# A change to a kernel

A Trainium2 kernel in raw Bass. Each change is traced through the code before it is run; then its result is given, and at the end why.

## The inputs

From the reference program:

~~~python
kernel_name = 'mk_hybrid_d2_jaxref_r8_a5ae06'
~~~

The reference program's inputs, by name, type and shape:

~~~text
L0_attn_a_x: float32 [4, 1024, 128]
L0_attn_a_w_qkv: float32 [128, 384]
L0_attn_a_w_out: float32 [128, 128]
L0_attn_a_b_out: float32 [128]
L0_attn_b_Wq: float32 [128, 128]
L0_attn_b_bq: float32 [128]
L0_attn_b_Wk: float32 [128, 128]
L0_attn_b_bk: float32 [128]
L0_attn_b_Wv: float32 [128, 128]
L0_attn_b_bv: float32 [128]
L0_attn_b_Wo: float32 [128, 128]
L0_attn_b_bo: float32 [128]
L0_attn_b_decay_params: float32 [16, 2]
L0_attn_b_mix_weights: float32 [16, 2]
L0_ffn_router_w: float32 [128, 8]
L0_ffn_w_in: float32 [8, 128, 128]
L0_ffn_b_in: float32 [8, 128]
L0_ffn_w_out: float32 [8, 128, 128]
L0_ffn_b_out: float32 [8, 128]
L1_attn_a_Wqkv: float32 [384, 128]
L1_attn_a_bqkv: float32 [384]
L1_attn_a_Wgate: float32 [128, 128]
L1_attn_a_bgate: float32 [128]
L1_attn_a_Wout: float32 [128, 128]
L1_attn_a_bout: float32 [128]
L1_attn_a_pos_bias: float32 [68, 16]
L1_attn_a_offsets: int32 [68]
L1_attn_b_qw: float32 [128, 128]
L1_attn_b_kw: float32 [128, 128]
L1_attn_b_vw: float32 [128, 128]
L1_attn_b_ow: float32 [128, 128]
L1_ffn_router_w: float32 [128, 8]
L1_ffn_w1: float32 [8, 128, 128]
L1_ffn_w2: float32 [8, 128, 128]
L1_ffn_shared_gate_up: float32 [128, 256]
L1_ffn_shared_down: float32 [128, 128]
L1_ffn_shared_gate_w: float32 [128, 1]
~~~

## The kernel

This version passes the check below. Parts that the changes do not touch are left out, as marked.

~~~python
import concourse.bass as bass
from concourse import mybir
from contextlib import ExitStack
fp32 = mybir.dt.float32
bf16 = mybir.dt.bfloat16
i32 = mybir.dt.int32
ALU = mybir.AluOpType
ACT = mybir.ActivationFunctionType
AX = mybir.AxisListType
B, T, D = 4, 1024, 128
H, HD = 16, 8
E = 8
P = 128
TILES = B * T // P
TPB = T // P
CH = 512
TPC = CH // P
NCH = B * T // CH
G, GH = 4, 4
PARTS = 3
# ... lines 21 to 34 left out
        self.sem, self.base = sem, 1
# ... lines 36 to 39 left out
def hybrid_program(nc, t, out):
    ctx = ExitStack()
    with ctx:
        used = {}
        def sb(name, shape, dt=fp32, where=ctx):
            used[name] = used.get(name, 0) + 1
            name += f"_{used[name]}" if used[name] > 1 else ""
            return where.enter_context(nc.sbuf_tensor(name, shape, dt))
# ... lines 48 to 50 left out
        def sig(name):
            if name not in signals:
                signals[name] = Signal(ctx.enter_context(nc.semaphore(name)))
                nc.sync.sem_inc(signals[name].sem, 1)
            return signals[name]
# ... lines 56 to 62 left out
        bank = [ctx.enter_context(nc.psum_tensor(f"bank{i}", [P, CH], fp32)) for i in range(8)]
# ... lines 64 to 83 left out
        def prologue():
            W = T + 127
            with ExitStack() as mem:
# ... lines 87 to 115 left out
                loaded, filled, three_set = sig("pro_loaded"), sig("pro_filled"), sig("pro_three_set")
# ... lines 117 to 127 left out
                def _(sp):
                    for dst, src in ((x_sb[:, 0:TILES, :], t["x"].rearrange("(n p) f -> p n f", p=P)),
# ... lines 130 to 136 left out
                        sp.dma_start(dst, src).then_inc(loaded.sem, 16)
# ... lines 138 to 149 left out
                def _(pool):
                    nc.gpsimd.memset(three[:], 1.0).then_inc(three_set.sem, 1)
                    nc.gpsimd.memset(V_sb[:], 1.0).then_inc(filled.sem, 1)
                    nc.gpsimd.memset(x_sb[:, TILES:TILES + TPC, :], 0.0).then_inc(filled.sem, 1)
                    nc.gpsimd.memset(meanvar[:, TILES:TILES + TPC, :], 0.0).then_inc(filled.sem, 1)
                    nc.gpsimd.memset(rstd[:, TILES:TILES + TPC], 1.0).then_inc(filled.sem, 1)
                    nc.gpsimd.memset(eps[:], EPS).then_inc(filled.sem, 1)
                @block.vector
                def _(v):
# ... lines 159 to 163 left out
                    v.wait_ge(*loaded(16 * LOADS))
# ... lines 165 to 207 left out
                    nc.vector.tensor_tensor(row_parts[:, 2, :], row_rest[:], row_parts[:, 1, :], ALU.subtract).then_inc(rows_ready.sem, 1)
# ... lines 209 to 221 left out
                def _(pe):
                    pe.wait_ge(*loaded(16 * LOADS))
# ... lines 224 to 274 left out
        def project(cfg):
            rope, biased, gated = cfg["rope"], cfg["biased"], cfg["gated"]
            far = cfg["kind"] == "decay"
            NQ = 4 if rope else 2
            with ExitStack() as mem:
# ... lines 280 to 286 left out
                full = sb("full", [P, 2, CH], where=mem)
# ... lines 288 to 292 left out
                far_full = sb("far_full", [P, 2, CH], where=mem) if far else None
                far_rest = sb("far_rest", [P, 2, CH], where=mem) if far else None
                far_split = sb("far_split", [P, 2, 2, PARTS, 2, CH], bf16, where=mem) if far else None
                far_made, far_hi, far_left, far_mid, far_lo = (sig("pj_far_product"), sig("pj_far_high"), sig("pj_far_rest"),
                                                               sig("pj_far_middle"), sig("pj_far_low"))
                ln = norm_signals()
                loaded, scaled = sig("pj_loaded"), sig("pj_bias_scaled")
# ... lines 300 to 303 left out
                f_ready, hi_ready = sig("pj_float_ready"), sig("pj_high_ready")
                r_ready, mid_ready, lo_ready = sig("pj_rest_ready"), sig("pj_middle_ready"), sig("pj_low_ready")
# ... lines 306 to 314 left out
                def _(sp):
                    sp.dma_start(w[:], cfg["w"].rearrange("p (n f) -> p n f", f=P)).then_inc(loaded.sem, 16)
                    if biased:
                        sp.dma_start(b_qk[:], cfg["b_qk"]).then_inc(loaded.sem, 16)
                        sp.dma_start(b_v[:], cfg["b_v"].partition_broadcast(P)).then_inc(loaded.sem, 16)
                    if rope:
                        sp.dma_start(turn[:], t["turn"].rearrange("p (n f) -> p n f", f=T)).then_inc(loaded.sem, 16)
                    if far:
                        for g in range(G):
                            sp.dma_start(factor[LN_D * g:LN_D * (g + 1), :, :],
                                         at(far_d, g * (GH * 4 * T), [[0, HD], [4 * T, GH], [1, 4 * T]])).then_inc(loaded.sem, 16)
                    with sp.Fori(0, B) as b:
                        for half in range(2):
# ... lines 328 to 334 left out
                            for n, dst in enumerate((q6_d, k6_d) if far else ()):
                                sp.wait_ge(*far_lo(8 * b + 4 * half + 2 * n + 2))
                                for g in range(G):
                                    sp.dma_start(
                                        at(dst, b * (PARTS * 2 * LN_D * T) + (g * B * PARTS * 2 * LN_D * T + half * CH),
                                           [[T, LN_D], [LN_D * T, PARTS * 2], [1, CH]]),
                                        far_split[LN_D * g:LN_D * (g + 1), half, n, :, :, :].rearrange("p a n t -> p (a n) t")).then_inc(stored[half].sem, 16)
# ... lines 342 to 344 left out
                def _(pe):
                    pe.wait_ge(*loaded(16 * nloads))
# ... lines 347 to 369 left out
                def _(act):
                    scalar_statistics(act, ln)
                    def copy_transposed(c, slot):
                        act.wait_ge(*ln["transposed"](c + 1))
                        if not isinstance(c, int):
                            act.wait_ge(*(g_made if gated else v_made)(c - 1))
                        nc.scalar.activation(xTc[:, slot, :], bank[0][:], ACT.Copy).then_inc(ln["copied"].sem, 1)
                    act.wait_ge(*loaded(16 * nloads))
# ... lines 378 to 380 left out
                    with act.Fori(0, B) as b:
                        for half in range(2):
                            c = b * 2 + half
                            copy_transposed(c + 1, 1 - half)
                            for n in range(2):
                                m = 2 * c + n
                                if not rope:
                                    act.wait_ge(*made[n](c + 1))
                                    act.wait_ge(*r_ready(2 * c))
                                    if far:
                                        act.wait_ge(*far_made(4 * c))
                                    if biased:
                                        ins = nc.scalar.activation(full[:, n, :], bank[1 + n][:], ACT.Identity,
                                                                   bias=(b_q[:, 0:1], b_qk[:, 1:2])[n],
                                                                   scale=(SCALE, 1.0)[n])
                                    else:
                                        ins = nc.scalar.activation(full[:, n, :], bank[1 + n][:], ACT.Copy,
# ... lines 398 to 401 left out
                                nc.scalar.activation(split[:, half, n, 0, :], full[:, n, :], ACT.Copy).then_inc(hi_ready.sem, 1)
                            if not biased:
                                act.wait_ge(*v_made(c + 1))
                                for k in range(TPC):
# ... lines 406 to 419 stand in the diff
                                                     bias=b_qk[:, 2:3]).then_inc(g_out.sem, 1)
                @block.vector
                def _(v):
                    vector_statistics(v, ln)
                    v.wait_ge(*loaded(16 * nloads))
# ... lines 425 to 427 left out
                    with v.Fori(0, B) as b:
                        for half in range(2):
# ... lines 430 to 439 left out
                            if biased:
                                v.wait_ge(*v_made(c + 1))
                                for k in range(TPC):
                                    ins = nc.vector.tensor_tensor(v_slot(b, half, k),
                                                                  bank[5][:, k * P:(k + 1) * P].rearrange("p (g h d) -> p g h d", g=G, h=GH),
# ... lines 445 to 468 stand in the diff
                        with pool.Fori(0, B) as b:
                            for half in range(2):
                                c = b * 2 + half
                                for n in range(2):
                                    pool.wait_ge(*turned(2 * c + n + 1))
                                    pool.wait_ge(*r_ready(2 * c))
                                    nc.gpsimd.tensor_tensor(full[:, n, :], direct[:, n, :], partner[:, n, :],
                                                            ALU.add).then_inc(f_ready.sem, 1)
                if far:
                    @block.gpsimd
                    def _(pool):
                        pool.wait_ge(*loaded(16 * nloads))
                        with pool.Fori(0, B) as b:
                            for half in range(2):
                                c = b * 2 + half
                                for k in range(4):
                                    if k % 2 == 0:
                                        pool.wait_ge(*f_ready(2 * c + k // 2 + 1))
                                    pool.wait_ge(*far_left(4 * c + max(0, k - 1)))
                                    nc.gpsimd.tensor_tensor(far_full[:, k % 2, :], full[:, k // 2, :],
                                                            factor[:, k, half * CH:(half + 1) * CH],
                                                            ALU.mult).then_inc(far_made.sem, 1)
            close_norm(ln)
            for s, n in ((far_made, 4 * NCH * far), (far_hi, 4 * NCH * far), (far_left, 4 * NCH * far),
                         (far_mid, 4 * NCH * far), (far_lo, 4 * NCH * far)):
                s.close(n)
            for s, n in ((loaded, 16 * nloads), (scaled, int(biased)), (v_made, NCH), (g_made, NCH * gated),
                         (v_out, NCH), (g_out, NCH * gated), (turned, 2 * NCH * rope), (f_ready, 2 * NCH),
                         (hi_ready, 2 * NCH), (r_ready, 2 * NCH), (mid_ready, 2 * NCH), (lo_ready, 2 * NCH),
                         (stored[0], 16 * NSTORE * B), (stored[1], 16 * NSTORE * B)):
                s.close(n)
            for s in made:
                s.close(NCH)
        def attend(cfg):
            kind = cfg["kind"]
            full = kind == "decay"
            adds = kind == "sparse"
            STEPS = G * B
            def key_tiles(I):
                if full:
                    return [(j % 2 ^ I) * TPC + j // 2 for j in range(TPB)]
                return [0] + [j for j in range(TPC * I, TPC * (I + 1)) if j] + list(range(1, TPC * I))
            units = [(I, j, 0 if full else max(0, P * j - CH * I)) for I in range(T // CH) for j in key_tiles(I)]
            U = len(units)
            far = [full and j // TPC != I for I, j, q0 in units]
            near = [(u, h) for u in range(U) for h in range(GH)
                    if kind != "causal" and not far[u] and not (adds and h == GH - 1)]
            NB = len(near)
            def changed(it, u, h):
                return it * NB + near.index((u, h)) + 1
            chunk_end = [u == U - 1 or units[u + 1][0] != units[u][0] for u in range(U)]
            diagonal = [] if kind != "causal" else [u for u, (I, j, q0) in enumerate(units) if j >= TPC * I]
# ... lines 521 to 527 stand in the diff
                due = sum(wide[:k + 1]) * sum(p[3] for p in parts) / sum(wide)
                while n < NP and sum(p[3] for p in parts[:n + 1]) <= due + 1e-6:
                    n += 1
                slot_end.append(n)
            assert n == NP
            def slot(u, h):
                k = u * GH + h
                return range(slot_end[k - 1] if k else 0, slot_end[k]) if u < UM else range(0)
# ... lines 536 to 540 left out
            MW = TABX if full else T
            with ExitStack() as mem:
                QA = [sb(f"QA{i}", [ROWS + 1, GH, T], bf16, where=mem) for i in range(B)]
                KA = [sb(f"KA{i}", [ROWS + 1, GH, T], bf16, where=mem) for i in range(B)]
                QF = [sb(f"QF{i}", [FAR_ROWS + 1, GH, T], bf16, where=mem) for i in range(2 * full)]
                KF = [sb(f"KF{i}", [FAR_ROWS + 1, GH, T], bf16, where=mem) for i in range(2 * full)]
# ... lines 547 to 560 left out
                far_ready = [sig(f"at_far_operands{i}") for i in range(2)]
                ready = [sig(f"at_operands{i}") for i in range(B)]
                once = sig("at_constants")
                filled = sig("at_filled")
# ... lines 565 to 568 left out
                n_ready, n_turned, n_copied, n_stored = (sig("at_negated"), sig("at_negated_turned"),
# ... lines 570 to 575 left out
                NFAR = PARTS * 2
                NROW = 16 * (1 + full)
# ... lines 578 to 588 left out
                def _(sp):
# ... lines 590 to 599 left out
                    def load_far(g, b):
                        base = step_of(g, b) * (PARTS * 2 * LN_D * T)
                        row = 0
                        for r in range(PARTS):
                            rows = (PARTS - r) * 2 * HD
                            sp.dma_start(QF[b % 2][row:row + rows, :, :], at(q6_d, base, [[GH * T, rows], [1, GH * T]])).then_inc(far_ready[b % 2].sem, 16)
                            sp.dma_start(KF[b % 2][row:row + rows, :, :],
                                         at(k6_d, base + r * (2 * LN_D * T), [[0, PARTS - r], [GH * T, 2 * HD], [1, GH * T]])).then_inc(far_ready[b % 2].sem, 16)
# ... lines 608 to 620 left out
                    def load_tab_e(g):
# ... lines 622 to 627 left out
                        if adds:
                            if not isinstance(g, int) or g > 0:
                                sp.wait_ge(*scores(g * (B * U * GH)))
                                sp.sem_inc(t_seen.sem, 1)
                            sp.dma_start(tab_p[:], at(biasp_t, g * (PARTS * P * T), [[T, P], [P * T, PARTS], [1, T]])).then_inc(tabp.sem, 16)
                    def store_row(b, it):
                        sp.wait_ge(*n_copied(it + 1))
                        sp.dma_start(QA[b][ROWS:ROWS + 1, :, :], nrow[:]).then_inc(n_stored.sem, 16)
                        if full:
                            sp.dma_start(QF[b % 2][FAR_ROWS:FAR_ROWS + 1, :, :], nrow[:]).then_inc(n_stored.sem, 16)
# ... lines 638 to 673 left out
                def _(pe):
# ... lines 675 to 685 left out
                    def values(g, b, u):
                        it = step_of(g, b)
                        I, j, q0 = units[u]
                        pe.wait_ge(*exped((it * U + u + 1) * GH))
# ... lines 690 to 726 left out
                        pe.wait_ge(*ident_made(1))
                    first_scores(0, 0, range(NP))
                    turn_maxima(0)
                    def body(g, b, last):
# ... lines 731 to 739 stand in the diff
                        slots = [(u, h) for u in range(U) for h in range(GH)]
                        LAG = 2
                        if not last:
                            first_scores(ng, nb, range(ahead(-1)))
                        for k, (u, h) in enumerate(slots):
# ... lines 745 to 750 stand in the diff
                                if u > 0:
                                    values(g, b, u - 1)
                                if not last and u == UM:
                                    turn_maxima(it + 1)
                        if full:
                            for k in range(len(slots) - LAG, len(slots)):
                                if not far[slots[k][0]]:
                                    lower_scores(g, b, *slots[k])
                        values(g, b, U - 1)
                    over_steps(pe, body)
                @block.scalar
                def _(act):
                    def copy_row(it):
                        act.wait_ge(*n_turned(it + 1))
                        if not (isinstance(it, int) and it == 0):
                            act.wait_ge(*n_stored(NROW * it))
                        nc.scalar.activation(nrow[:], bank[M_BANKS[0]][0:GH * TPB, 0:P], ACT.Copy).then_inc(n_copied.sem, 1)
                    copy_row(0)
                    def copy_output(it, I):
                        act.wait_ge(*summed(it * U + max(n for n, x in enumerate(units) if x[0] == I) + 1))
                        if not (isinstance(it, int) and it == 0):
                            act.wait_ge(*o_stored[I](it * (16 * GH)))
                        nc.scalar.activation(Ov[:, I, :], bank[O_BANK][:], ACT.Copy).then_inc(o_out.sem, 1)
                    def body(g, b, last):
                        it = step_of(g, b)
                        for u in range(U):
                            I, j, q0 = units[u]
                            for h in range(GH):
                                n = (it * U + u) * GH + h
                                if (u, h) in near:
                                    act.wait_ge(*(lowered if full else biased)(changed(it, u, h)))
                                else:
                                    act.wait_ge(*scores(n + 1))
                                if h == 0 and b + u > 0:
                                    act.wait_ge(*summed(it * U + u - 1))
                                elif h == 0:
                                    act.wait_ge(*summed(it * U))
# ... lines 788 to 796 left out
                def _(v):
                    nc.vector.memset(mx[:], NEG * 1e8)
                    nc.vector.memset(bank[O_BANK][:], 0.0).then_inc(filled.sem, 1)
                    v.wait_ge(*filled(1))
# ... lines 801 to 826 left out
                    def body(g, b, last):
# ... lines 828 to 831 left out
                        for u in range(U):
                            I, j, q0 = units[u]
                            c0 = CH * I + q0 - P * j + (CH - P if full else 0)
                            for h in range(GH):
                                if b == 0 and (u, h) in near[0:GH - adds]:
                                    v.wait_ge(*tabe[h](g * 16 + 16))
                                if (u, h) in near:
                                    v.wait_ge(*scores((it * U + u) * GH + h + 1))
                                    s = bank[S_BANKS[h]][:, 0:CH - q0]
                                    nc.vector.tensor_tensor(s, s, tab_e[:, h, c0:c0 + CH - q0],
                                                            ALU.mult if full else ALU.add).then_inc(biased.sem, 1)
# ... lines 843 to 847 left out
                if diagonal:
                    @block.gpsimd
                    def _(pool):
                        def body(g, b, last):
                            it = step_of(g, b)
                            for k, u in enumerate(diagonal):
                                pool.wait_ge(*exped((it * U + u + 1) * GH))
# ... lines 855 to 875 left out
        def finish_attention(cfg):
            gated, biased = cfg["gated"], cfg["out_biased"]
            with ExitStack() as mem:
# ... lines 879 to 883 left out
                R = sb("R", [P, B, T], where=mem)
                loaded, den_in = sig("fa_loaded"), sig("fa_denominators")
# ... lines 886 to 891 left out
                NL = 1 + biased
                @block.sync
                def _(sp):
                    sp.dma_start(den[:], at(ol_d, HD * T, [[VW * T, B * H], [CH, T // CH], [1, CH]])).then_inc(den_in.sem, 16)
                    sp.dma_start(w_o[:], cfg["w_o"]).then_inc(loaded.sem, 16)
                    if biased:
                        sp.dma_start(b_o[:], cfg["b_o"].partition_broadcast(P)).then_inc(loaded.sem, 16)
# ... lines 899 to 931 left out
                if biased:
                    @block.gpsimd
                    def _(pool):
                        pool.wait_ge(*loaded(16 * NL))
# ... lines 936 to 940 left out
                def _(pe):
                    pe.wait_ge(*loaded(16 * NL))
                    for b in range(B):
                        pe.wait_ge(*normed(b + 1))
                        for c in range(T // CH):
                            for k in range(TPC):
# ... lines 947 to 950 left out
            for s in o_in + r_in:
                s.close(16)
            for s, n in ((loaded, 16 * NL), (den_in, 16), (inverted, 1), (inv_stored, 16),
# ... lines 954 to 960 stand in the diff
                w_r = sb("w_r", [P, NR], where=mem)
                xn = sb("xn", [P, 2, TPC, D], where=mem)
                xTc = sb("xTc", [P, 2, CH], where=mem)
                logits = sb("logits", [P, TILES, NR], where=mem)
                top = sb("top", [P, 2, TILES], where=mem)
                place = sb("place", [P, 2, TILES], where=mem)
                second = sb("second", [P, TILES, E], where=mem)
                shifted = sb("shifted", [P, TILES, E], where=mem)
                hit = sb("hit", [P, 2, TILES, E], where=mem)
                number = sb("number", [P, E], where=mem)
                total = sb("total", [P, 2, TILES], where=mem)
                ln = norm_signals()
                loaded, made, kept = sig("ro_loaded"), sig("ro_logits"), sig("ro_logits_kept")
                xT_kept = sig("ro_transposed_kept")
                step, shift_ready, exp_ready = sig("ro_step"), sig("ro_shifted"), sig("ro_exp")
                block = mem.enter_context(nc.Block())
                @block.sync
# ... lines 978 to 983 stand in the diff
                    tensor_transpose(pe, ln, xn, 0, 0)
                    with pe.Fori(0, NCH // 2) as cc:
                        for half in range(2):
# ... lines 987 to 990 left out
                            for k in range(TPC):
# ... lines 992 to 995 left out
                def _(act):
                    scalar_statistics(act, ln)
                    def copy_transposed(c, slot):
# ... lines 999 to 1002 left out
                        nc.scalar.activation(xTc[:, slot, :], bank[0][:], ACT.Copy).then_inc(ln["copied"].sem, 1)
                    copy_transposed(0, 0)
                    with act.Fori(0, NCH // 2) as cc:
                        for half in range(2):
# ... lines 1007 to 1009 left out
                            nc.scalar.activation(mem_xT[:, bass.ds(c * CH, CH)], xTc[:, half, :], ACT.Copy).then_inc(xT_kept.sem, 1)
                    act.wait_ge(*shift_ready(1))
                    nc.scalar.activation(shifted[:], shifted[:], ACT.Exp).then_inc(exp_ready.sem, 1)
                    if shared:
                        nc.scalar.activation(total[:, 1, :], logits[:, :, E], ACT.Exp, scale=-1.0).then_inc(exp_ready.sem, 1)
                @block.vector
                def _(v):
                    vector_statistics(v, ln)
                    vector_normalise(v, ln, xn, 0, 0)
                    with v.Fori(0, NCH // 2) as cc:
                        for half in range(2):
# ... lines 1021 to 1023 left out
                            nc.vector.tensor_copy(logits[:, bass.ds(c * TPC, TPC), :],
                                                  bank[1][:, 0:TPC * 16].rearrange("p (n f) -> p n f", f=16)[:, :, 0:NR]).then_inc(kept.sem, 1)
                    v.wait_ge(*kept(NCH))
                    v.wait_ge(*loaded(32))
# ... lines 1028 to 1034 left out
                    for n in range(2):
                        src = logits[:, :, 0:E] if n == 0 else second[:]
                        chained(nc.vector.tensor_reduce(top[:, n, :], src, AX.X, ALU.max))
                        if n == 0:
                            nc.vector.tensor_tensor(shifted[:], src, top[:, 0, :].unsqueeze(2).to_broadcast(wide),
                                                    ALU.subtract).then_inc(shift_ready.sem, 1)
# ... lines 1041 to 1046 left out
                        if n == 0:
                            chained(nc.vector.tensor_scalar(second[:], hit[:, 0, :, :], NEG, None, ALU.mult))
                            chained(nc.vector.tensor_tensor(second[:], second[:], logits[:, :, 0:E], ALU.add))
                    chained(nc.vector.tensor_tensor(hit[:, 0, :, :], hit[:, 0, :, :], hit[:, 1, :, :], ALU.add))
                    v.wait_ge(*exp_ready(1 + shared))
                    if shared:
                        chained(nc.vector.tensor_scalar(total[:, 1, :], total[:, 1, :], 1.0, None, ALU.add))
                        chained(nc.vector.reciprocal(weight[:, :, E], total[:, 1, :]))
# ... lines 1055 to 1057 left out
                    chained(nc.vector.tensor_tensor(weight[:, :, 0:E], hit[:, 0, :, :],
                                                    total[:, 0, :].unsqueeze(2).to_broadcast(wide), ALU.mult))
                    steps[0] = done[0]
            close_norm(ln)
            for s, n in ((loaded, 32), (made, NCH), (kept, NCH), (xT_kept, NCH), (step, steps[0]), (shift_ready, 1),
# ... lines 1063 to 1076 stand in the diff
                gate = sb("gate", [P, CH], where=mem) if shared else None
                wst = sb("wst", [P, 2, P], where=mem)
                wT = sb("wT", [P, 2, P], where=mem)
                loaded, filled = sig("ex_loaded"), sig("ex_filled")
                up, active, down, added = sig("ex_up"), sig("ex_active"), sig("ex_down"), sig("ex_added")
# ... lines 1082 to 1094 stand in the diff
                        for k in range(TPC):
                            sp.dma_start(b_down[k * E:(k + 1) * E, k * P:(k + 1) * P], cfg["b_down"]).then_inc(loaded.sem, 16)
                    if spreads:
                        spread_tables(sp)
                if not shared:
                    @block.gpsimd
                    def _(pool):
                        nc.gpsimd.memset(b_down[:], 0.0).then_inc(filled.sem, 1)
                        nc.gpsimd.memset(wst[:], 0.0).then_inc(filled.sem, 1)
                        pool.wait_ge(*filled(2))
                        with pool.Fori(0, NCH // 2) as cc:
                            for half in range(2):
                                c = cc * 2 + half
                                pool.wait_ge(*turned(cc * 2))
                                nc.gpsimd.tensor_copy(wst[:, half, 0:TPC * E].rearrange("p (n e) -> p n e", e=E),
# ... lines 1110 to 1116 stand in the diff
                        pe.wait_ge(*added_before(c, half, e))
                        for k in range(TPC):
                            ins = nc.tensor.matmul(bank[Y_BANKS[d % 2]][:, k * P:(k + 1) * P],
                                                   h[:, d % 2, k * P:(k + 1) * P], w_down[:, e, :], start=True, stop=True)
                        ins.then_inc(down.sem, 1)
                    def added_before(c, half, e):
                        if e >= 2:
                            return added(c * ADDS + (e - 1) * TPC)
                        return added(c * ADDS if half == 0 else c * ADDS - (not shared) - (1 - e) * TPC)
                    with pe.Fori(0, NCH // 2) as cc:
                        for half in range(2):
                            c = cc * 2 + half
                            moving = xT[:, bass.ds(c * CH, CH)]
                            for e in range(NE):
                                if e < E:
                                    pe.wait_ge(*active(c * E + (e - 1 if e >= 2 else 0)))
                                    nc.tensor.matmul(bank[H_BANKS[e % 2]][:], w_up[:, e, :], moving, start=True,
                                                     stop=True).then_inc(up.sem, 1)
                                else:
                                    pe.wait_ge(*gated(c))
                                    for i, bk in ((E, GATE_BANK), (E + 1, UP_BANK)):
                                        ins = nc.tensor.matmul(bank[bk][:], w_up[:, i, :], moving, start=True, stop=True)
# ... lines 1139 to 1141 left out
                                if e == 3 and not shared:
# ... lines 1143 to 1145 left out
                                if e == 6 and not shared:
                                    pe.wait_ge(*wT_ready(c + 1))
                                    nc.tensor.matmul(bank[B_BANK][:], wT[:, half, :], b_down[:], start=True,
                                                     stop=True).then_inc(bias_made.sem, 1)
# ... lines 1150 to 1156 stand in the diff
                            for e in range(E):
                                n, d = c * NE + e, half * NE + e
                                act.wait_ge(*up(c * E + e + 1))
                                act.wait_ge(*down(n - 1 if e >= 2 or half else c * NE))
                                if shared:
# ... lines 1162 to 1165 left out
                                ins.then_inc(active.sem, 1)
                                if e == 4 and not shared:
                                    act.wait_ge(*turned(c + 1))
                                    act.wait_ge(*bias_made(c))
                                    nc.scalar.activation(wT[:, half, :], bank[B_BANK][:, 0:P], ACT.Copy).then_inc(wT_ready.sem, 1)
                            if shared:
                                act.wait_ge(*up_shared(c + 1))
                                act.wait_ge(*gated(c))
                                nc.scalar.activation(gate[:], bank[GATE_BANK][:], act_fn).then_inc(gate_done.sem, 1)
                @block.vector
                def _(v):
                    with v.Fori(0, NCH // 2) as cc:
                        for half in range(2):
                            c = cc * 2 + half
                            x_c = [x_sb[:, bass.ds(c * TPC + k, 1), :] for k in range(TPC)]
                            for e in range(NE):
                                d = half * NE + e
                                if e == E:
                                    v.wait_ge(*gate_done(c + 1))
                                    v.wait_ge(*down(c * NE + E - 1))
                                    nc.vector.tensor_tensor(h[:, d % 2, :], gate[:], bank[UP_BANK][:],
                                                            ALU.mult).then_inc(gated.sem, 1)
                                v.wait_ge(*down(c * NE + e + 1))
                                for k in range(TPC):
                                    if e > 0:
                                        v.wait_ge(*added(c * ADDS + (e - 1) * TPC + k + 1))
                                    nc.vector.scalar_tensor_tensor(out=x_c[k], in0=bank[Y_BANKS[d % 2]][:, k * P:(k + 1) * P].unsqueeze(1),
                                                                   scalar=weight[:, bass.ds(c * TPC + k, 1), e], in1=x_c[k],
                                                                   op0=ALU.mult, op1=ALU.add).then_inc(added.sem, 1)
                            if not shared:
                                v.wait_ge(*added(c * ADDS + NE * TPC))
                                v.wait_ge(*bias_made(c + 1))
# ... lines 1198 to 1204 stand in the diff
                s.close(n)
        def epilogue():
            with ExitStack() as mem:
                stored = sig("x_stored")
# ... lines 1209 to 1214 left out
        def attention(cfg):
            with ExitStack() as mem:
                if cfg["gated"]:
                    gate_sb[0] = sb("gate_sb", [P, B * T], where=mem)
                project(cfg)
                attend(cfg)
                finish_attention(cfg)
        def moe(cfg, spreads):
# ... lines 1223 to 1230 stand in the diff
            dict(kind="decay", rope=False, biased=True, gated=False, out_biased=True, w=t["w1"], nw=3,
                 b_qk=t["bqk1"], b_v=t["bv1"], w_o=t["wo1"], b_o=t["bo1"]),
            dict(kind="sparse", rope=False, biased=True, gated=True, out_biased=True, w=t["w2"], nw=4,
                 b_qk=t["bqk2"], b_v=t["bv2"], w_o=t["wo2"], b_o=t["bo2"]),
            dict(kind="causal", rope=True, biased=False, gated=False, out_biased=False, w=t["w3"], nw=5,
                 w_o=t["wo3"]),
        ]
        ffn0 = dict(shared=0, w_r=t["wr0"], w_up=t["wup0"], w_down=t["wdn0"], b_up=t["bup0"], b_down=t["bdn0"])
        ffn1 = dict(shared=1, w_r=t["wr1"], w_up=t["wup1"], w_down=t["wdn1"])
        prologue()
        for n, ffn in enumerate((ffn0, ffn0, ffn1, ffn1)):
            attention(attentions[n])
            moe(ffn, spreads=n == 0)
        epilogue()
def kernel(**inputs):
# ... lines 1246 to 1256 left out
    def experts(w):
        return np.ascontiguousarray(w.transpose(1, 0, 2).reshape(P, -1))
# ... lines 1259 to 1315 left out
~~~

## The check

Each version is built for the chip and then run in the instruction-level simulator with its race detector on. The run must end, and the outputs must be finite and agree with the reference within bounds. A version can fail by a data race, a semaphore race, a deadlock, NaN or inf, wrong values, a read of memory that it has not written, or a refusal by the build. The simulator fills memory that was never written with NaN and refuses most reads of bytes that still belong to an earlier tile.

## Change 1, to the kernel above

~~~diff
--- before.py
+++ after.py
@@ -406,14 +406,15 @@
                                     ins = nc.scalar.activation(v_slot(b, half, k),
                                                                bank[5][:, k * P:(k + 1) * P].rearrange("p (g h d) -> p g h d", g=G, h=GH), ACT.Copy)
                                 ins.then_inc(v_out.sem, 1)
-                            for k in range(4 if far else 0):
-                                m = 4 * c + k
-                                act.wait_ge(*far_made(m + 1))
-                                nc.scalar.activation(far_split[:, half, k // 2, 0, k % 2, :], far_full[:, k % 2, :],
-                                                     ACT.Copy).then_inc(far_hi.sem, 1)
-                                act.wait_ge(*far_left(m + 1))
-                                nc.scalar.activation(far_split[:, half, k // 2, 1, k % 2, :], far_rest[:, k % 2, :],
-                                                     ACT.Copy).then_inc(far_mid.sem, 1)
+                            for k in range(5 if far else 0):
+                                if k < 4:
+                                    act.wait_ge(*far_made(4 * c + k + 1))
+                                    nc.scalar.activation(far_split[:, half, k // 2, 0, k % 2, :], far_full[:, k % 2, :],
+                                                         ACT.Copy).then_inc(far_hi.sem, 1)
+                                if k > 0:
+                                    act.wait_ge(*far_left(4 * c + k))
+                                    nc.scalar.activation(far_split[:, half, (k - 1) // 2, 1, (k - 1) % 2, :],
+                                                         far_rest[:, (k - 1) % 2, :], ACT.Copy).then_inc(far_mid.sem, 1)
                             if gated:
                                 act.wait_ge(*g_made(c + 1))
                                 nc.scalar.activation(gate_sb[0][:, bass.ds(c * CH, CH)], bank[6][:], ACT.Sigmoid,
@@ -445,24 +446,29 @@
                                                                   b_v[:, :].rearrange("p (g h d) -> p g h d", g=G, h=GH), ALU.add)
                                 ins.then_inc(v_out.sem, 1)
                             for n in range(2):
-                                m = 2 * c + n
-                                v.wait_ge(*hi_ready(m + 1))
+                                v.wait_ge(*hi_ready(2 * c + n + 1))
                                 nc.vector.tensor_tensor(rest[:, n, 0, :], full[:, n, :], split[:, half, n, 0, :],
                                                         ALU.subtract).then_inc(r_ready.sem, 1)
-                                v.wait_ge(*r_ready(m + 1))
+                            for n in range(2):
+                                v.wait_ge(*r_ready(2 * c + n + 1))
                                 nc.vector.tensor_copy(split[:, half, n, 1, :], rest[:, n, 0, :]).then_inc(mid_ready.sem, 1)
-                                v.wait_ge(*mid_ready(m + 1))
+                            for n in range(2):
+                                v.wait_ge(*mid_ready(2 * c + n + 1))
                                 nc.vector.tensor_tensor(split[:, half, n, 2, :], rest[:, n, 0, :], split[:, half, n, 1, :],
                                                         ALU.subtract).then_inc(lo_ready.sem, 1)
-                            for k in range(4 if far else 0):
-                                m = 4 * c + k
-                                v.wait_ge(*far_hi(m + 1))
-                                v.wait_ge(*far_lo(4 * c + max(0, k - 1)))
-                                nc.vector.tensor_tensor(far_rest[:, k % 2, :], far_full[:, k % 2, :], far_split[:, half, k // 2, 0, k % 2, :],
-                                                        ALU.subtract).then_inc(far_left.sem, 1)
-                                v.wait_ge(*far_mid(m + 1))
-                                nc.vector.tensor_tensor(far_split[:, half, k // 2, 2, k % 2, :], far_rest[:, k % 2, :],
-                                                        far_split[:, half, k // 2, 1, k % 2, :], ALU.subtract).then_inc(far_lo.sem, 1)
+                            for k in range(5 if far else 0):
+                                if k < 4:
+                                    v.wait_ge(*far_hi(4 * c + k + 1))
+                                    v.wait_ge(*far_lo(4 * c + max(0, k - 1)))
+                                    nc.vector.tensor_tensor(far_rest[:, k % 2, :], far_full[:, k % 2, :],
+                                                            far_split[:, half, k // 2, 0, k % 2, :],
+                                                            ALU.subtract).then_inc(far_left.sem, 1)
+                                if k > 0:
+                                    v.wait_ge(*far_mid(4 * c + k))
+                                    nc.vector.tensor_tensor(far_split[:, half, (k - 1) // 2, 2, (k - 1) % 2, :],
+                                                            far_rest[:, (k - 1) % 2, :],
+                                                            far_split[:, half, (k - 1) // 2, 1, (k - 1) % 2, :],
+                                                            ALU.subtract).then_inc(far_lo.sem, 1)
                 if rope:
                     @block.gpsimd
                     def _(pool):
@@ -521,7 +527,7 @@
             parts = [(h, i, m, min(CH, (T if full else P * (i + 1)) - CH * m))
                      for i in range(TPB) for h in range(GH) for m in range(T // CH) if full or P * (i + 1) > CH * m]
             NP = len(parts)
-            UM = U - 2
+            UM = U - (1 if full else 2)
             wide = [(CH - q0) * (3 if far[u] else 1) for u, (I, j, q0) in enumerate(units[:UM]) for h in range(GH)]
             slot_end, n = [], 0
             for k in range(len(wide)):
@@ -731,9 +737,8 @@
                         it = step_of(g, b)
                         nb = (b + 1) % B
                         ng = g + 1 if nb == 0 else g
-                        pe.wait_ge(*n_stored(NROW * (it + 1)))
-                        if full:
-                            pe.wait_ge(*far_ready[b % 2](g * (2 * 16 * NFAR) + (b // 2 + 1) * (16 * NFAR)))
+                        if not full:
+                            pe.wait_ge(*n_stored(NROW * (it + 1)))
                         pe.wait_ge(*filled(1))
                         if not last:
                             pe.wait_ge(*ready[nb]((ng + 1) * (16 * NLOAD)))
@@ -745,6 +750,9 @@
                             second_scores(g, b, u, h)
                             if not last:
                                 first_scores(ng, nb, range(ahead(k - 1), ahead(k)))
+                            if full and k == LAG:
+                                pe.wait_ge(*n_stored(NROW * (it + 1)))
+                                pe.wait_ge(*far_ready[b % 2](g * (2 * 16 * NFAR) + (b // 2 + 1) * (16 * NFAR)))
                             if full and k >= LAG and not far[slots[k - LAG][0]]:
                                 lower_scores(g, b, *slots[k - LAG])
                             if h == GH - 1:
@@ -954,7 +962,7 @@
                          (gated_s, B * gated), (normed, B), (made, 2 * B), (added, 2 * B),
                          (bias_added, B * biased)):
                 s.close(n)
-        def route(cfg, mem_xT, weight):
+        def route(cfg, mem_xT, weight, w_up, w_down, weights_in):
             shared = cfg["shared"]
             NR = E + shared
             with ExitStack() as mem:
@@ -978,6 +986,8 @@
                 def _(sp):
                     sp.dma_start(w_r[:], cfg["w_r"]).then_inc(loaded.sem, 16)
                     sp.dma_start(number[:], t["number"].partition_broadcast(P)).then_inc(loaded.sem, 16)
+                    sp.dma_start(w_up[:], cfg["w_up"].rearrange("p (e f) -> p e f", f=P)).then_inc(weights_in.sem, 16)
+                    sp.dma_start(w_down[:], cfg["w_down"].rearrange("p (e f) -> p e f", f=P)).then_inc(weights_in.sem, 16)
                 @block.tensor
                 def _(pe):
                     pe.wait_ge(*loaded(32))
@@ -1063,14 +1073,12 @@
                          (exp_ready, 1 + shared)):
                 s.close(n)
         steps = [0]
-        def experts(cfg, xT, weight, spreads):
+        def experts(cfg, xT, weight, w_up, w_down, weights_in, spreads):
             shared = cfg["shared"]
             NR = E + shared
             NE = E + shared
             act_fn = ACT.Silu if shared else ACT.Gelu_apprx_tanh
             with ExitStack() as mem:
-                w_up = sb("w_up", [P, E + 2 * shared, P], where=mem)
-                w_down = sb("w_down", [P, NE, P], where=mem)
                 b_up = sb("b_up", [P, E], where=mem)
                 b_down = sb("b_down", [P, CH], where=mem)
                 h = sb("h", [P, 2, CH], where=mem)
@@ -1082,13 +1090,11 @@
                 gated, up_shared, gate_done = sig("ex_gated"), sig("ex_up_shared"), sig("ex_gate")
                 staged, turned, wT_ready, bias_made = sig("ex_weights_staged"), sig("ex_weights_turned"), sig("ex_weights_ready"), sig("ex_bias")
                 block = mem.enter_context(nc.Block())
-                NL = 2 if shared else 3 + TPC
+                NL = 0 if shared else 1 + TPC
                 ADDS = NE * TPC + (not shared)
                 H_BANKS, GATE_BANK, UP_BANK, Y_BANKS, B_BANK = (0, 1), 2, 3, (4, 5), 6
                 @block.sync
                 def _(sp):
-                    sp.dma_start(w_up[:], cfg["w_up"].rearrange("p (e f) -> p e f", f=P)).then_inc(loaded.sem, 16)
-                    sp.dma_start(w_down[:], cfg["w_down"].rearrange("p (e f) -> p e f", f=P)).then_inc(loaded.sem, 16)
                     if not shared:
                         sp.dma_start(b_up[:], cfg["b_up"]).then_inc(loaded.sem, 16)
                         sp.wait_ge(*filled(1))
@@ -1110,7 +1116,9 @@
                                                       weight[:, bass.ds(c * TPC, TPC), 0:E]).then_inc(staged.sem, 1)
                 @block.tensor
                 def _(pe):
-                    pe.wait_ge(*loaded(16 * NL))
+                    pe.wait_ge(*weights_in(32))
+                    if not shared:
+                        pe.wait_ge(*loaded(16 * NL))
                     def down_products(c, half, e):
                         d = half * NE + e
                         pe.wait_ge(*(active(c * E + e + 1) if e < E else gated(c + 1)))
@@ -1150,7 +1158,8 @@
                             down_products(c, half, NE - 1)
                 @block.scalar
                 def _(act):
-                    act.wait_ge(*loaded(16 * NL))
+                    if not shared:
+                        act.wait_ge(*loaded(16 * NL))
                     with act.Fori(0, NCH // 2) as cc:
                         for half in range(2):
                             c = cc * 2 + half
@@ -1198,7 +1207,7 @@
                                 dst = x_sb[:, bass.ds(c * TPC, TPC), :]
                                 nc.vector.tensor_tensor(dst, dst, bank[B_BANK][:, :].rearrange("p (n f) -> p n f", f=D),
                                                         ALU.add).then_inc(added.sem, 1)
-            for s, n in ((loaded, 16 * NL), (filled, 2 * (not shared)), (up, NCH * E), (active, NCH * E), (gated, NCH * shared), (down, NCH * NE),
+            for s, n in ((weights_in, 32), (loaded, 16 * NL), (filled, 2 * (not shared)), (up, NCH * E), (active, NCH * E), (gated, NCH * shared), (down, NCH * NE),
                          (added, NCH * ADDS), (up_shared, NCH * shared), (gate_done, NCH * shared),
                          (staged, NCH * (not shared)), (turned, NCH * (not shared)), (wT_ready, NCH * (not shared)),
                          (bias_made, NCH * (not shared))):
@@ -1223,8 +1232,11 @@
             with ExitStack() as mem:
                 xT = sb("xT", [P, B * T], where=mem)
                 weight = sb("weight", [P, TILES, E + 1], where=mem)
-                route(cfg, xT, weight)
-                experts(cfg, xT, weight, spreads)
+                w_up = sb("w_up", [P, E + 2 * cfg["shared"], P], where=mem)
+                w_down = sb("w_down", [P, E + cfg["shared"], P], where=mem)
+                weights_in = sig("ex_weights_in")
+                route(cfg, xT, weight, w_up, w_down, weights_in)
+                experts(cfg, xT, weight, w_up, w_down, weights_in, spreads)
         attentions = [
             dict(kind="causal", rope=False, biased=False, gated=False, out_biased=True, w=t["w0"], nw=3,
                  w_o=t["wo0"], b_o=t["bo0"]),
~~~

### Trace

1. Hunks in diff order.
- Project, scalar: the far loop becomes five trips; the high copy is for k, the middle copy for k-1 (`far_split`, `far_full`, `far_rest`, `far_hi`, `far_mid`).
- Project, vector: rest, middle and low become three loops over n; the far loop becomes five trips.
- Attend: `UM` becomes U-1 for decay.
- PE body: for decay, the `n_stored` and `far_ready` waits move to k == LAG.
- Route and experts: `w_up` and `w_down` are allocated in `moe`, loaded in route's block on `weights_in`; `NL` is 0 or 1 + TPC; the waits of PE and scalar change; a close entry is added.

2. Far pipeline, can it lock? For c=0, k=0: Pool makes product 0, scalar copies high 0 (`far_hi` 1), and vector passes `far_hi(1)` and `far_lo(0)` and gives `far_left` 1. For k=1: Pool waits `far_left(0)`, scalar makes high 1, passes `far_left(1)` and makes middle 0. Vector passes `far_hi(2)` and `far_lo(0)`, writes rest 1, passes `far_mid(1)` and makes low 0. For k=2: Pool needs `far_left(1)`, scalar needs `far_made(3)` and later `far_left(2)`, vector needs `far_hi(3)` and `far_lo(1)`. All are issued earlier. For k=4 scalar needs `far_left(4)`, from vector k=3, and vector needs `far_mid(4)`. No cycle appears, and each count ends at four per chunk, matching `4 * NCH * far`.

3. Are two slots enough? Product 2 overwrites `far_full[:, 0]` after `far_left(4c+1)`. That subtraction is the last reader, and scalar's high copy precedes it through `far_hi`. Rest 2 overwrites `far_rest[:, 0]` after `far_lo(4c+1)`; low 0 ran only after `far_mid(4c+1)`, so the scalar reader is finished too. At the next chunk k=0 asks `far_lo(4c)`, the whole previous chunk, and k=1 asks the same value, enough for slot 1. At c=7 the same arithmetic gives final counts of 32.

4. Does the store see complete pieces? SP waits `far_lo(8b + 4half + 2n + 2)`. For n=0 lows 0 and 1 are complete; each follows its own middle and high. The index `(k - 1) // 2, ..., (k - 1) % 2` gives (0,0), (0,1), (1,0), (1,1), as before.

5. Rest, middle and low for n. Vector waits `hi_ready(2c+1)`, `hi_ready(2c+2)`, then `r_ready(2c+1)` for middle 0, and `mid_ready(2c+1)` for low 0. Each read of its own result has a semaphore wait. Buffers for n=0 and n=1 are distinct. Might scalar's high 1 need low 0 of the same chunk? The printed waits are `made[n](c + 1)`, `r_ready(2 * c)` and `far_made(4 * c)`, none of which does. Pool in the rope form asks `turned(2c+n+1)` and `r_ready(2c)`, also free of it. Lines 398-401 are left out, a store wait there being on an earlier use of the half.

6. Rest reuse across chunks. Rest 0 of the next chunk follows low 0 and low 1 of this one on the same in-order vector queue, with the vector work of lines 430-439, which is left out, in between. Vector's wait on the next chunk's `hi_ready` stands before that write and likely covers both lows.

7. `UM` for decay: U = 16, so UM = 15. `wide` covers units 0 to 14, 60 slots. The last `due` is the full sum of parts, so `assert n == NP` holds with NP = 64. PE reaches u=15, h=3, which is k=63, and calls `turn_maxima(it + 1)` there, so that call is still made.

8. Can that late turn lock? Before it PE issues second score 63, lower score 61, and `values(14)`, which asks exped 60. Scalar's exps 62 and 63 need lower scores issued after the turn, while vector needs only score 64 to finish its own work. Where scalar copies row it+1 is in lines 788-796, left out; whether before or after the last exps, it awaits PE's turn, which does not need those exps, and `n_stored(NROW * (it + 1))`, which PE has already passed at k == LAG. No cycle from the printed lines.

9. Moved waits: which slots run before them? Key tiles for I=0 run 0, 4, 1, 5, 2, 6, 3, 7. Unit 0 (j=0) is near, slots 0 to 3; unit 1 (j=4) is far, from k=4. The wait comes at k=2, before lower score 0 and before any far product, so `QF` and `KF` and their row are covered. For near second scores the table multiply comes next (`ALU.mult`), so a negated maximum must be added after it, in `lower_scores`; the body of `second_scores` is left out. After the first trip, `ready[nb]` was waited in the previous body for `QA` and `KA`.

10. The same wait also stood before `first_scores(ng, nb, range(ahead(-1)))`. Does it guard `bank[M_BANKS[0]]`, which `copy_row` reads on scalar? Formerly `n_stored(NROW * (it + 1))` implied that copy was done before first scores of the next step. Now parts for k=-1 to 2 are issued earlier. `values(g, b, U - 1)` still waits `exped` for all 64 exps. If the copy precedes the last exp in scalar's FIFO, this orders it; if it follows, a wait inside `first_scores` could. Both places are left out, so this is the open risk, a possible bank conflict, not an established one.

11. Weights. `w_up` takes at most 10 × 512 = 5120 bytes and `w_down` 9 × 512 = 4608. They live through route, whose scratch is small beside attend's `QA` and `KA` (64 KiB together), so space is not at issue. The allocation encloses both calls, so route's scratch and experts' buffers cannot overlap it. Earlier users of these bytes are in closed blocks.

12. Semaphore `weights_in`: two DMAs add 32, `pe.wait_ge(*weights_in(32))` asks for the full count plus base, and the close entry is 32. No partial count is waited for. `sig` is called outside the block and its increment is on SP ahead of the DMAs. Route closes only its own `loaded` at 32, which the new DMAs do not touch.

13. `NL`: unshared is one `b_up` plus four `b_down` pieces, 5 = 1 + TPC. Shared has none, and PE and scalar skip the wait. Scalar's shared path printed uses PSUM and `gate`, no loaded operand. PE is the only printed reader of `w_up` and `w_down`. Closing with 0 matches the existing style of `NCH * shared`.

14. Weighing: the far pipeline, the reordered splits and the weight prefetch all close on counts. The riskiest access is the early first score write to the maxima bank beside `copy_row`; the line most able to close it is `pe.wait_ge(*exped((it * U + u + 1) * GH))` in `values(g, b, U - 1)`, if the copy stands before the last exp. The forecast is a pass, with a race on that bank as the main alternative.

Verdict before the run: it passes the check (chance of passing: 69 in 100).

### Result

The version failed with a data race.

~~~text
PsumBankConflict: PSUM bank conflict (core 0): PE WRITE(bank4) and the earlier Activation READ(bank4) both use PSUM bank 4, partitions 0-31, and nothing orders them: the earlier instruction is Activation instruction #1094 and engine PE is only synchronized with Activation instructions through #1093.
Prior Instruction I-16463 : ACT Activation wait:S[at_negated_turned]>=18 out=[dt.bfloat16@nrow_2_set:[[128, 32], [1, 128]]] in=[dt.float32@bank4_set:[[512, 32], [1, 128]], 0, 1, 0] func=ActivationFunctionType.Copy  update:S[at_negated_copied]++1
Current Instruction I-11724 :  PE Matmult wait:S[at_maxima]>=R[PE_tmp_11721] out=[dt.float32@bank4_set:[[512, 128], [1, 512]]] in=[dt.bfloat16@KA1_2_set:[[4096, 72], [1, 512]], dt.bfloat16@QA1_2_set:[[4096, 72], [1, 128]]] start_tensor_calc=True stop_tensor_calc=True tile_size=(128, 128) tile_position=(0, 0)  update:S[at_first_scores]++1
~~~

## Trying a fix

Step 10 names the access left open. Activation #1094 is `copy_row` reading bank4 into `nrow_2`; PE's `first_scores` matmul, synchronized only through #1093, overwrites it. Moving decay's `n_stored` wait to `k == LAG` removed that order. PE needs `n_copied(it + 1)` before its first next-step score.

~~~diff
--- before.py
+++ after.py
@@ -738,5 +738,7 @@
                         nb = (b + 1) % B
                         ng = g + 1 if nb == 0 else g
-                        if not full:
+                        if full:
+                            pe.wait_ge(*n_copied(it + 1))
+                        else:
                             pe.wait_ge(*n_stored(NROW * (it + 1)))
                         pe.wait_ge(*filled(1))
~~~

`copy_row(it)` raises `n_copied` to `it + 1` after its read of the bank, so every early `first_scores` write is ordered behind it. The old `n_stored` wait at this place already implied that count, so no new cycle or count arises, and Activation's increments follow one another in order. The later operand wait stays moved. The main remaining risk is a fault hidden behind this one, in the later `turn_maxima` or the prefetched weights. Chance of passing: 83 in 100.

The patched version passed the check.

The run confirms that waiting for the copy orders PE's early writes; the patched version was not run on a chip. The patch cures the fault. PE now starts none of the body's products, neither those first scores nor the second scores of the first slots, until `copy_row` has finished. The row store's wait and the `far_ready` wait stay at `k == LAG`. No other printed place shows the slip. No run tested the UM, far pipeline or weight hunks alone.

## Why change 1 failed

By the PSUM page of the Trainium skill, accesses of two engines to one bank and quadrant must be ordered. Before the change, `n_stored(NROW * (it + 1))` implied the copy, because SP stores a row only after `n_copied(it + 1)`. The wait on 18 makes `copy_row(0)` likely. A chip could be harmed: for overlapping accesses that page reports `PSUM_COLLISION` and wrong read data, and a late copy would read the new scores.

The trace in hindsight. Step 10 reached the right bank and the right pair, but looked for protection only in `values(g, b, U - 1)` with its wait on all 64 exps and in the unseen `first_scores`. It assumed that a preceding body always stands between the turn and the new first scores. For the first trip none does. PE runs `first_scores(0, 0, range(NP))`, `turn_maxima(0)`, then `body` directly, where `first_scores(ng, nb, range(ahead(-1)))` and the k = 0 call precede the first `values`. Scalar's `copy_row(0)` is printed ahead of its body, so a wait for any exp would cover it, but no printed line of PE waits for an exp before those calls. The waits `filled(1)` and `ready[nb]` say nothing of scalar.

Step 14 then named the exp wait as the closing line and forecast a pass on a condition it had not established. Step 9 called the moved wait sufficient for `QF`, `KF` and the row, which is true of those buffers only. Step 8 was also wrong in detail: unit 15 is (I, j) = (1, 3), a far unit, so PE issues no lower score for slots 60 to 63, and scalar's exps 62 and 63 wait on `scores(n + 1)`, not on lower scores after the turn. For the same reason PE issues no lower score 61, and vector's last printed multiply is for slot 59 and waits for score 60, not 64. Its finding of no cycle is not harmed by this. The semaphore counts of steps 12 and 13 hold.

To carry over. When a wait is moved later past accesses to any shared memory, list every completion it implied through other queues, here the scalar copy behind the row store. Then run the first trip from the prologue, where no earlier loop body supplies a substitute.
